# A change to a kernel

A Trainium2 kernel in Tile for eight cores. Each change is traced through the code before it is run; then its result is given, and at the end why.

## The inputs

From the reference program:

~~~python
kernel_name = 'mk_recurrent_d1_jaxref_r8_78caa7'
~~~

The reference program's inputs, by name, type and shape, before any split over the cores:

~~~text
L0_attn_hidden_states: bfloat16 [2, 1024, 512]
L0_attn_in_proj_w: bfloat16 [10304, 512]
L0_attn_conv_weight: bfloat16 [6144, 4]
L0_attn_conv_bias: bfloat16 [6144]
L0_attn_dt_bias: bfloat16 [64]
L0_attn_A_log: bfloat16 [64]
L0_attn_D: bfloat16 [64]
L0_attn_norm_weight: bfloat16 [4096]
L0_attn_out_proj_w: bfloat16 [512, 4096]
L0_ffn_lora_A: bfloat16 [8, 16, 512]
L0_ffn_lora_B: bfloat16 [8, 512, 16]
L0_ffn_W: bfloat16 [512, 512]
L0_ffn_bias: bfloat16 [512]
L0_ffn_lora_weights: bfloat16 [8]
~~~

## The kernel

This version passes the check below.

~~~python
from contextlib import ExitStack
import concourse.bass as bass
from concourse import mybir
from concourse.kernels.custom_comms.mesh import (
    tile_mesh_allgather_device,
    tile_mesh_reducescatter_device,
)
dt = mybir.dt
ALU = mybir.AluOpType
AF = mybir.ActivationFunctionType
BF = dt.bfloat16
F32 = dt.float32
ALL = ("core_a", "core_b", "hbm")
RG = [list(range(8))]
B, L, DM = 2, 1024, 512
NBLK, CPB, Q = 4, 4, 128
LOG_FLOOR = -87.0
NEG = -30000.0
def input_shard_spec():
    return {
        "L0_attn_dt_bias": (ALL,),
        "L0_attn_A_log": (ALL,),
        "L0_attn_D": (ALL,),
        "L0_attn_norm_weight": (ALL,),
        "L0_attn_out_proj_w": (None, ALL),
        "L0_ffn_lora_B": (None, ALL, None),
        "L0_ffn_W": (ALL, None),
        "L0_ffn_bias": (ALL,),
    }
def kernel(tc, ins, outs):
    nc = tc.nc
    V, S, G, T = nc.vector, nc.scalar, nc.gpsimd, nc.tensor
    X = ins["L0_attn_hidden_states"]
    W = ins["L0_attn_in_proj_w"]
    CW, CB_ = ins["L0_attn_conv_weight"], ins["L0_attn_conv_bias"]
    out = outs[0]
    pid = nc.partition_id()
    ET = mybir.EngineType
    with ExitStack() as es:
        cp = es.enter_context(tc.sbuf_pool(name="const", bufs=1))
        wp = es.enter_context(tc.sbuf_pool(name="work", bufs=2))
        kp = es.enter_context(tc.sbuf_pool(name="chunk", bufs=3))
        pmm = es.enter_context(tc.psum_pool(name="pmm", bufs=4))
        psm = es.enter_context(tc.psum_pool(name="psm", bufs=1))
        py = es.enter_context(tc.psum_pool(name="py", bufs=1))
        pos = es.enter_context(tc.psum_pool(name="pos", bufs=1))
        pto = es.enter_context(tc.psum_pool(name="pto", bufs=1))
        xs = [cp.tile([128, CPB, DM], BF, name=f"xs{n}") for n in range(NBLK)]
        xT = [cp.tile([128, CPB * 4, Q], BF, name=f"xT{n}") for n in range(NBLK)]
        wT = {nm: cp.tile([128, 4, r], BF, name=f"wT{nm}") for nm, r in (("c", 128), ("b", 128), ("x", 512), ("z", 512))}
        hb = cp.tile([128, 6, 2, 3 + L], BF, name="hb")
        Gt = cp.tile([128, 16, 128], BF, name="Gt")
        R = cp.tile([128, 8, CPB, 128], BF, name="R")
        ones = cp.tile([128, 128], BF, name="ones")
        mh = cp.tile([128, 4], F32, name="mh")
        eps = cp.tile([128, 1], F32, name="eps")
        sq = cp.tile([128, 512], BF, name="sq")
        w0 = cp.tile([128, 4], F32, name="w0")
        ident = cp.tile([128, 128], BF, name="ident")
        triu = cp.tile([128, 128], BF, name="triu")
        tril = cp.tile([128, 128], BF, name="tril")
        diag = cp.tile([128, 4, 3, 128], BF, name="diag")
        gm = cp.tile([128, 63], BF, name="gm")
        wdf = cp.tile([128, 4, 72], BF, name="wdf")
        Aneg = cp.tile([128, 8], F32, name="Aneg")
        woT = cp.tile([128, 4, DM], BF, name="woT")
        xcol = cp.tile([128, 16, 64], BF, name="xcol")
        Sst = [cp.tile([128, 512], BF, name=f"Sst{i}") for i in range(2)]
        blk = [dict() for _ in range(NBLK)]
        ck = [dict() for _ in range(16)]
        def load_x(n, c0, c1, eng):
            b, hf = divmod(n, 2)
            eng.dma_start(out=xs[n][:, c0:c1],
                          in_=X[b, hf * 512 + c0 * 128:hf * 512 + c1 * 128, :].rearrange("(c p) d -> p c d", p=128))
        def load_wT(nm, off, rows):
            nc.sync.dma_start_transpose(wT[nm][:], W[bass.ds(pid * rows + off, rows), :])
        def small(name, shape, src, eng):
            t = cp.tile(shape, BF, name=name)
            eng.dma_start(out=t[:], in_=src)
            return t
        bc128 = lambda k, w: ins[k][:].unsqueeze(0).broadcast_to([128, w])
        def pool_diag():
            for bk in range(4):
                G.tensor_tensor(out=diag[:, bk], in0=ident[:].unsqueeze(1).broadcast_to([128, 3, 128]),
                                in1=cwx[:, bk, 1:4].unsqueeze(2).broadcast_to([128, 3, 128]), op=ALU.mult)
        def pool_mask():
            G.affine_select(out=gm[:], in_=ones[:, 0:63], compare_op=ALU.is_ge, fill=0.0, base=-2,
                            pattern=[[-2, 63]], channel_multiplier=1)
            for cmp, fill, base, pat, cm in (
                    (ALU.is_ge, 0.0, 0, [[0, 8], [1, 128]], -2),
                    (ALU.is_ge, 0.0, 1, [[0, 8], [-1, 128]], 2),
                    (ALU.not_equal, 1.0, -64, [[-1, 8], [0, 128]], 1),
                    (ALU.not_equal, 1.0, -72, [[-1, 8], [0, 128]], 1)):
                G.affine_select(out=R[:, :, 0, :], in_=R[:, :, 0, :], compare_op=cmp, fill=fill, base=base, pattern=pat, channel_multiplier=cm)
        def prep_small_weights():
            lbT = cp.tile([128, 64], BF, name="lbT")
            pl = psm.tile([128, 512], BF, name="psm")
            T.transpose(pl[:, 0:64], lbs[:].rearrange("o n r -> o (n r)"), ident[0:64, 0:64])
            S.copy(out=lbT[:], in_=pl[:, 0:64])
            pw = pmm.tile([128, 512], F32, name="pmm")
            pwv = pw[:, 0:288].rearrange("p (k o) -> p k o", k=4)
            for k in range(4):
                ks = slice(k * 128, (k + 1) * 128)
                T.matmul(pwv[:, k, 8:72], lhsT=wf_n[:, ks], rhs=ident[0:64, 0:64], start=True, stop=False)
                T.matmul(pwv[:, k, 8:72], lhsT=la_n[:, ks], rhs=lbT[:], start=False, stop=True)
                T.matmul(pwv[:, k, 0:8], lhsT=wdt_n[:, ks], rhs=ident[0:8, 0:8], start=True, stop=True)
            S.copy(out=wdf[:], in_=pwv)
        def ln_stats(n, cs):
            w = len(cs)
            st = wp.tile([128, w, 6], F32, name=f"st{w}")
            mv = wp.tile([128, w, 2], F32, name=f"mv{w}")
            rs = wp.tile([128, w], F32, name=f"rs{w}")
            for i, c in enumerate(cs):
                V.bn_stats(out=st[:, i], in_=xs[n][:, c])
            for i, c in enumerate(cs):
                V.bn_aggr(out=mv[:, i], in_=st[:, i])
            if n < 2:
                S.activation(out=rs[:], in_=mv[:, :, 1], func=AF.Ln, bias=eps[:])
                S.activation(out=rs[:], in_=rs[:], func=AF.Exp, scale=-0.5)
            else:
                V.tensor_scalar(out=rs[:], in0=mv[:, :, 1], scalar1=1e-5, scalar2=None, op0=ALU.add)
                G.tensor_tensor(out=rs[:], in0=rs[:], in1=mh[:, 0:w], op=ALU.pow)
            return n, cs, mv, rs
        def ln_norm(n, cs, mv, rs, only):
            for i, c in enumerate(cs):
                if i in only:
                    V.tensor_scalar(out=xs[n][:, c], in0=xs[n][:, c], scalar1=mv[:, i, 0:1], scalar2=rs[:, i:i + 1],
                                    op0=ALU.subtract, op1=ALU.mult)
        def ln_apply(n, cs, mv, rs, only=range(4)):
            ln_norm(n, cs, mv, rs, only)
            c0, c1 = cs[0], cs[-1] + 1
            nc.sync.dma_start_transpose(xT[n][:, c0 * 4:c1 * 4], xs[n][:, c0:c1].rearrange("p c d -> p (c d)"))
        def xTk(n, k):
            return xT[n][:].rearrange("p (c k) t -> p c k t", k=4)[:, :, k, :]
        def dtffn(n):
            d = blk[n]
            d["v"] = cp.tile([128, CPB, 8], F32, name=f"dtv{n}")
            d["fpre"] = cp.tile([128, CPB, 64], F32, name=f"fpre{n}")
            p = psm.tile([128, 512], F32, name="psm")
            pv = p[:, 0:288].rearrange("p (c o) -> p c o", c=CPB)
            for c in range(CPB):
                for k in range(4):
                    T.matmul(pv[:, c, :], lhsT=xT[n][:, c * 4 + k, :], rhs=wdf[:, k, :], start=(k == 0), stop=(k == 3))
            V.tensor_tensor(out=d["v"][:], in0=pv[:, :, 0:8],
                            in1=dtb[:].unsqueeze(1).broadcast_to([128, CPB, 8]), op=ALU.add)
            V.tensor_tensor(out=d["fpre"][:], in0=pv[:, :, 8:72],
                            in1=fb[:].unsqueeze(1).broadcast_to([128, CPB, 64]), op=ALU.add)
        def nle():
            S.preload_act_table_set("natural_log_exp_and_others")
        def D_neg(n):
            d = blk[n]
            d["na"] = na = cp.tile([128, CPB, 8], F32, name=f"dtna{n}")
            V.scalar_tensor_tensor(out=na[:], in0=d["v"][:], scalar=-1.0, in1=d["v"][:], op0=ALU.mult, op1=ALU.min)
        def D_chain(n, mid=()):
            mid = list(mid)
            step = lambda: mid and mid.pop(0)()
            d = blk[n]
            mk = lambda nm, t=F32: cp.tile([128, CPB, 8], t, name=f"{nm}{n}")
            v, na = d["v"], d["na"]
            S.activation(out=na[:], in_=na[:], func=AF.Exp)
            S.activation(out=na[:], in_=na[:], func=AF.Ln, bias=1.0)
            step()
            d["dt"] = dtp = mk("dtp")
            V.scalar_tensor_tensor(out=dtp[:], in0=v[:], scalar=0.0, in1=na[:], op0=ALU.max, op1=ALU.add)
            step()
            da = mk("da")
            V.tensor_tensor(out=da[:], in0=dtp[:], in1=Aneg[:].unsqueeze(1).broadcast_to([128, CPB, 8]), op=ALU.mult)
            V.tensor_scalar(out=da[:], in0=da[:], scalar1=LOG_FLOOR, scalar2=None, op0=ALU.max)
            step()
            d["dah"] = dah = cp.tile([128, 2, CPB, 8], BF, name=f"dah{n}")
            V.tensor_copy(out=dah[:, 0], in_=da[:])
            V.tensor_tensor(out=dah[:, 1], in0=da[:], in1=dah[:, 0], op=ALU.subtract)
            d["ldt"] = ldt = mk("ldt")
            V.tensor_scalar(out=ldt[:], in0=dtp[:], scalar1=1e-18, scalar2=None, op0=ALU.max)
        def D_ldt(n):
            S.activation(out=blk[n]["ldt"][:], in_=blk[n]["ldt"][:], func=AF.Ln)
        def D_cums(n):
            d = blk[n]
            p = psm.tile([128, 512], F32, name="psm")
            dah = d["dah"]
            W8 = CPB * 8
            for i, m in enumerate((triu, tril, ones)):
                for j in range(2):
                    T.matmul(p[:, i * W8:(i + 1) * W8], lhsT=m[:], rhs=dah[:, j].rearrange("p c h -> p (c h)"),
                             start=(j == 0), stop=(j == 1))
            cv = p[:, 0:W8].rearrange("p (c h) -> p c h", c=CPB)
            gs = Gt[:, n * CPB:(n + 1) * CPB]
            q = d["ldt"]
            V.scalar_tensor_tensor(out=q[:], in0=cv, scalar=-1.0, in1=q[:], op0=ALU.mult, op1=ALU.add)
            V.tensor_scalar(out=gs[:, :, 96:104], in0=cv, scalar1=-1.0, scalar2=None, op0=ALU.mult)
            V.scalar_tensor_tensor(out=gs[:, :, 104:112], in0=cv, scalar=-1.0, in1=gs[:, :, 96:104],
                                   op0=ALU.mult, op1=ALU.subtract)
            V.tensor_copy(out=gs[:, :, 64:72], in_=q[:])
            V.tensor_tensor(out=gs[:, :, 72:80], in0=q[:], in1=gs[:, :, 64:72], op=ALU.subtract)
            d["ewd"] = ewd = cp.tile([128, 3, CPB, 8], F32, name=f"ewd{n}")
            S.activation(out=ewd[:].rearrange("p a c h -> p (a c h)"), in_=p[:, 0:3 * W8], func=AF.Exp)
            d["wdt"] = wdt = cp.tile([128, CPB, 8], BF, name=f"wdt{n}")
            V.tensor_tensor(out=wdt[:], in0=ewd[:, 1], in1=d["dt"][:], op=ALU.mult)
            d["dec"] = dec = cp.tile([128, CPB, 8], BF, name=f"dec{n}")
            V.tensor_copy(out=dec[:], in_=ewd[:, 2])
        def segT(n):
            d = blk[n]
            p = psm.tile([128, CPB, 128], BF, name="psm")
            for c in range(CPB):
                T.transpose(p[:, c, :], Gt[:, n * CPB + c, :], ident[:])
            d["ls"] = ls = wp.tile([128, CPB, 128], BF, name="ls")
            V.tensor_copy(out=ls[:], in_=p[:])
            for i in range(2):
                nc.sync.dma_start(out=R[80 + i:81 + i], in_=ls[96 + 8 * i:104 + 8 * i])
            d["Lm"] = wp.tile([128, CPB, 8, 128], BF, name="Lm")
        def seg(n, q):
            d = blk[n]
            c, i = divmod(q, 2)
            p = pmm.tile([128, 512], F32, name="pmm")
            T.matmul(p[:].rearrange("p (h t) -> p h t", h=4), lhsT=d["ls"][0:82, c, :], rhs=R[0:82, i * 4:(i + 1) * 4, c, :],
                     start=True, stop=True)
            S.activation(out=d["Lm"][:, c, i * 4:(i + 1) * 4, :].rearrange("p h t -> p (h t)"), in_=p[:], func=AF.Exp)
        def inproj(n, i, eng=None):
            b, base = n // 2, (n % 2) * 512
            nm, col = ("x", i) if i < 4 else (("b", 0) if i == 4 else ("c", 0))
            p = pmm.tile([128, 512], F32, name="pmm")
            for k in range(4):
                T.matmul(p[:].rearrange("p (c t) -> p c t", c=CPB), lhsT=wT[nm][:, k, col * 128:(col + 1) * 128],
                         rhs=xTk(n, k), start=(k == 0), stop=(k == 3))
            o = hb[:, i, b, 3 + base:3 + base + 512]
            if eng is V:
                V.tensor_copy(out=o, in_=p[:])
            else:
                S.copy(out=o, in_=p[:])
        def tap0(n, bk):
            b, base = n // 2, (n % 2) * 512
            if "h0" not in blk[n]:
                blk[n]["h0"] = wp.tile([128, 4, 512], BF, name="h0")
            if n == 1:
                S.activation(out=blk[n]["h0"][:, bk], in_=hb[:, bk, b, base:base + 512], func=AF.Identity,
                             scale=w0[:, bk:bk + 1], bias=cbx[:, bk:bk + 1])
            else:
                V.tensor_scalar(out=blk[n]["h0"][:, bk], in0=hb[:, bk, b, base:base + 512], scalar1=cwx[:, bk, 0:1],
                                scalar2=cbx[:, bk:bk + 1], op0=ALU.mult, op1=ALU.add)
        def convbc(n, i, ks=range(4)):
            b, base = n // 2, (n % 2) * 512
            w, bias = (cwB, cbB) if i == 4 else (cwC, cbC)
            if 0 in ks:
                blk[n][f"cv{i}"] = wp.tile([128, 512], F32, name=f"cacc{i}")
            a = blk[n][f"cv{i}"]
            for k in ks:
                src = hb[:, i, b, base + k:base + k + 512]
                if k == 0:
                    V.tensor_scalar(out=a[:], in0=src, scalar1=w[:, 0:1], scalar2=bias[:], op0=ALU.mult, op1=ALU.add)
                else:
                    V.scalar_tensor_tensor(out=a[:], in0=src, scalar=w[:, k:k + 1], in1=a[:], op0=ALU.mult, op1=ALU.add)
        def silubc(n):
            d = blk[n]
            for i, nm in ((4, "Bch"), (5, "Cch")):
                d[nm] = t = wp.tile([128, CPB, 128], BF, name=nm)
                S.activation(out=t[:].rearrange("p c t -> p (c t)"), in_=d[f"cv{i}"][:], func=AF.Silu)
            d["g"] = g = wp.tile([128, CPB, 64], BF, name="g")
            S.activation(out=g[:], in_=d["fpre"][:], func=AF.Silu)
        def btok(n):
            d = blk[n]
            p = psm.tile([128, CPB, 128], BF, name="psm")
            for c in range(CPB):
                T.transpose(p[:, c, :], d["Bch"][:, c, :], ident[:])
            d["Btok"] = t = wp.tile([128, CPB, 128], BF, name="Btok")
            V.tensor_copy(out=t[:], in_=p[:])
        ph = lambda ap: ap.rearrange("s (p h) -> s p h", h=8)
        bc = lambda ap: ap.unsqueeze(1).broadcast_to([128, 64, 8])
        def convx(i):
            n, c = divmod(i, CPB)
            b, base = n // 2, (n % 2) * 512
            p = pmm.tile([128, 512], F32, name="pmm")
            pv = p[:].rearrange("s (p h) -> s h p", h=8)
            o = base + c * 128
            for bk in range(4):
                for k in range(4):
                    lt = blk[n]["h0"][:, bk, c * 128:(c + 1) * 128] if k == 0 else hb[:, bk, b, o + k:o + k + 128]
                    T.matmul(pv[:, 2 * bk:2 * bk + 2, :], lhsT=lt, rhs=ident[:] if k == 0 else diag[:, bk, k - 1, :],
                             start=(k == 0), stop=(k == 3))
            ck[i]["x"] = x = kp.tile([128, 512], BF, name="xc")
            S.activation(out=x[:], in_=p[:], func=AF.Silu)
        def zproj(i):
            n, c = divmod(i, CPB)
            p = pmm.tile([128, 512], F32, name="pmm")
            for k in range(4):
                T.matmul(p[:], lhsT=xT[n][:, c * 4 + k, :], rhs=wT["z"][:, k, :], start=(k == 0), stop=(k == 3))
            ck[i]["sz"] = sz = kp.tile([128, 512], BF, name="sz")
            S.activation(out=sz[:], in_=p[:], func=AF.Silu)
        def xD(i):
            e = ck[i]
            e["xD"] = y = kp.tile([128, 512], BF, name="xD")
            G.tensor_tensor(out=ph(y[:]), in0=ph(e["x"][:]), in1=bc(Db[:]), op=ALU.mult)
        def xw(i):
            n, c = divmod(i, CPB)
            if n % 2 == 1 and c == CPB - 1:
                return
            e = ck[i]
            e["xw"] = y = kp.tile([128, 512], BF, name="xw")
            G.tensor_tensor(out=ph(y[:]), in0=ph(e["x"][:]), in1=bc(blk[n]["wdt"][:, c, :]), op=ALU.mult)
        def cb(i):
            n, c = divmod(i, CPB)
            d, e = blk[n], ck[i]
            p = psm.tile([128, 512], F32, name="psm")
            T.matmul(p[:, 0:128], lhsT=d["Bch"][:, c, :], rhs=d["Cch"][:, c, :], start=True, stop=True)
            cbm = kp.tile([128, 128], BF, name="cbm")
            V.tensor_tensor(out=cbm[:], in0=p[:, 0:128], in1=triu[:], op=ALU.mult)
            M = d["Lm"][:, c]
            V.tensor_tensor(out=M, in0=M, in1=cbm[:].unsqueeze(1).broadcast_to([128, 8, 128]), op=ALU.mult)
        def yoff(i):
            n, c = divmod(i, CPB)
            e = ck[i]
            if n % 2 == 0 and c == 0:
                e["t2"] = e["xD"]
                return
            p = pos.tile([128, 512], F32, name="pos")
            T.matmul(p[:], lhsT=blk[n]["Cch"][:, c, :], rhs=Sst[n // 2][:], start=True, stop=True)
            t1 = kp.tile([128, 512], BF, name="t1")
            V.tensor_tensor(out=ph(t1[:]), in0=ph(p[:]), in1=bc(blk[n]["ewd"][:, 0, c, :]), op=ALU.mult)
            if not (n % 2 == 1 and c == CPB - 1):
                e["sd"] = sd = kp.tile([128, 512], BF, name="sd")
            e["t2"] = t = kp.tile([128, 512], BF, name="t2")
            (V if i == 15 else G).tensor_tensor(out=t[:], in0=t1[:], in1=e["xD"][:], op=ALU.add)
        def sdec(i):
            n, c = divmod(i, CPB)
            if "sd" in ck[i]:
                V.tensor_tensor(out=ph(ck[i]["sd"][:]), in0=ph(Sst[n // 2][:]), in1=bc(blk[n]["dec"][:, c, :]), op=ALU.mult)
        def state(i):
            n, c = divmod(i, CPB)
            e = ck[i]
            St = Sst[n // 2]
            if n % 2 == 1 and c == CPB - 1:
                return
            p = pos.tile([128, 512], F32, name="pos")
            T.matmul(p[:], lhsT=blk[n]["Btok"][:, c, :], rhs=e["xw"][:], start=True, stop=True)
            if n % 2 == 0 and c == 0:
                V.tensor_copy(out=St[:], in_=p[:])
            else:
                V.tensor_tensor(out=St[:], in0=p[:], in1=e["sd"][:], op=ALU.add)
        def ydiag(i):
            n, c = divmod(i, CPB)
            e = ck[i]
            p = py.tile([128, 512], F32, name="py")
            pv = ph(p[:])
            xv = ph(e["x"][:])
            for h in range(8):
                T.matmul(pv[:, :, h], lhsT=blk[n]["Lm"][:, c, h, :], rhs=xv[:, :, h], start=True, stop=True)
            e["p"] = pv
        def ysum(i):
            e = ck[i]
            pv = e["p"]
            e["y"] = y = kp.tile([128, 512], BF, name="y")
            V.tensor_tensor(out=y[:].rearrange("s (h p) -> s p h", h=8), in0=pv, in1=ph(e["t2"][:]), op=ALU.add)
            e["yz"] = yz = kp.tile([128, 512], BF, name="yz")
            V.tensor_tensor(out=yz[:], in0=y[:], in1=e["sz"][:], op=ALU.mult)
        def ynormA(i):
            e = ck[i]
            e["ss"] = ss = kp.tile([128, 1], F32, name="ss")
            S.activation(out=sq[:], in_=e["y"][:], func=AF.Square, accum_out=ss[:])
        def ynormB(i):
            e = ck[i]
            ss = e["ss"]
            V.tensor_scalar(out=ss[:], in0=ss[:], scalar1=1.0 / 512, scalar2=1e-5, op0=ALU.mult, op1=ALU.add)
            e["rr"] = rr = kp.tile([128, 1], F32, name="rr")
            G.tensor_tensor(out=rr[:], in0=ss[:], in1=mh[:, 0:1], op=ALU.pow)
        def yT(i, act):
            e = ck[i]
            p = pto.tile([128, 4, 128], BF, name="pto")
            for k in range(4):
                T.transpose(p[:, k, :], e["yz"][:, k * 128:(k + 1) * 128], ident[:])
            e["yT"] = t = kp.tile([128, 4, 128], BF, name="yT")
            if act:
                S.copy(out=t[:], in_=p[:])
            else:
                V.tensor_copy(out=t[:], in_=p[:])
        def outp(i):
            e = ck[i]
            p = (pto if i < 14 else pmm).tile([128, 512], F32, name="pto" if i < 14 else "pmm")
            for k in range(4):
                T.matmul(p[:], lhsT=e["yT"][:, k, :], rhs=woT[:, k, :], start=(k == 0), stop=(k == 3))
            j, o = piece_of[i]
            if o == 0:
                po_t[j] = wp.tile([128, len(pieces[j]), DM], BF, name="po")
            S.activation(out=po_t[j][:, o, :], in_=p[:], func=AF.Copy, scale=e["rr"][:])
        pieces = [range(0, 4), range(4, 8), range(8, 12), range(12, 15), range(15, 16)]
        piece_of = {}
        for j, r in enumerate(pieces):
            for i in r:
                piece_of[i] = (j, i - r[0])
        po_t = {}
        xch = {}
        def rscat(j):
            r = pieces[j]
            xch[j] = s = cp.tile([128, len(r), 64], BF, name=f"rsout{j}")
            tile_mesh_reducescatter_device(tc, s[:], po_t[j][:], "R p c (S f) -> S p c f", sizes={"S": 8}, replica_groups=RG)
        def gate(j):
            r = pieces[j]
            w = len(r)
            n, c0 = divmod(r[0], CPB)
            xch[j, "o"] = o = cp.tile([128, w, 64], BF, name=f"o{j}")
            V.tensor_tensor(out=o[:], in0=xch[j][:], in1=blk[n]["g"][:, c0:c0 + w], op=ALU.mult)
            V.tensor_tensor(out=o[:], in0=o[:], in1=xcol[:, r[0]:r[0] + w, :], op=ALU.add)
        def gather(j):
            r = pieces[j]
            w = len(r)
            n, c0 = divmod(r[0], CPB)
            f = wp.tile([128, w, 8, 64], BF, name="f")
            tile_mesh_allgather_device(tc, f[:], xch[j, "o"][:], "R p c f -> S p c R f", replica_groups=RG)
            b, t0 = n // 2, (n % 2) * 512 + c0 * 128
            nc.sync.dma_start(out=out[b, t0:t0 + w * 128, :].rearrange("(c p) d -> p c d", p=128),
                              in_=f[:].rearrange("p c r f -> p c (r f)"))
        start = tc.manual_schedule(engines={ET.PE, ET.Activation, ET.Pool, ET.SP, ET.DVE})
        start.__enter__()
        load_x(0, 0, 2, nc.sync)
        load_x(0, 2, 4, nc.sync)
        load_wT("c", 9216, 128)
        load_wT("b", 8192, 128)
        load_wT("x", 4096, 512)
        load_x(1, 0, 4, nc.sync)
        lb_n = small("lb_n", [64, 8, 16], ins["L0_ffn_lora_B"][:, :, :].rearrange("n o r -> o n r"), S)
        lw_b = small("lw_b", [64, 8], ins["L0_ffn_lora_weights"][:].unsqueeze(0).broadcast_to([64, 8]), S)
        wf_n = small("wf_n", [64, DM], ins["L0_ffn_W"][:, :], S)
        nle()
        la_n = small("la_n", [128, DM], ins["L0_ffn_lora_A"][:, :, :].rearrange("n r d -> (n r) d"), S)
        wdt_n = small("wdt_n", [8, DM], W[bass.ds(pid * 8 + 10240, 8), :], S)
        cwC = small("cwC", [128, 4], CW[bass.ds(pid * 128 + 5120, 128), :], G)
        cbC = small("cbC", [128, 1], CB_[bass.ds(pid * 128 + 5120, 128)].unsqueeze(1), G)
        cwB = small("cwB", [128, 4], CW[bass.ds(pid * 128 + 4096, 128), :], G)
        V.memset(ones[:], 1.0)
        V.memset(sq[:], 0.0)
        V.memset(mh[:], -0.5)
        V.memset(eps[:], 1e-5)
        V.memset(hb[:, :, :, 0:3], 0.0)
        V.memset(R[:, :, 0, :], NEG)
        V.memset(Gt[:].rearrange("p c k -> p (c k)").bitcast(dt.uint32), 0)
        V.memset(Gt[:, :, 80:82], -1.0)
        G.affine_select(out=ident[:], in_=ones[:], compare_op=ALU.is_equal, fill=0.0, base=0,
                        pattern=[[-1, 128]], channel_multiplier=1)
        cbB = small("cbB", [128, 1], CB_[bass.ds(pid * 128 + 4096, 128)].unsqueeze(1), G)
        cwx = small("cwx", [128, 4, 4], CW[bass.ds(pid * 512, 512), :].rearrange("(b p) k -> p b k", p=128), G)
        G.affine_select(out=triu[:], in_=ones[:], compare_op=ALU.is_ge, fill=0.0, base=0,
                        pattern=[[1, 128]], channel_multiplier=-1)
        G.affine_select(out=tril[:], in_=ones[:], compare_op=ALU.is_gt, fill=0.0, base=0,
                        pattern=[[-1, 128]], channel_multiplier=1)
        pool_mask()
        cbx = small("cbx", [128, 4], CB_[bass.ds(pid * 512, 512)].rearrange("(b p) -> p b", p=128), G)
        pool_diag()
        a = ln_stats(0, (0, 1))
        b_ = ln_stats(0, (2, 3))
        dtb = small("dtb", [128, 8], bc128("L0_attn_dt_bias", 8), S)
        alog = small("alog", [128, 8], bc128("L0_attn_A_log", 8), S)
        fb = small("fb", [128, 64], bc128("L0_ffn_bias", 64), S)
        ln_apply(*a)
        ln_apply(*b_)
        load_x(2, 0, 4, nc.sync)
        load_wT("z", 0, 512)
        lbs = cp.tile([64, 8, 16], BF, name="lbs")
        V.scalar_tensor_tensor(out=lbs[:], in0=lb_n[:], scalar=2.0,
                               in1=lw_b[:].unsqueeze(2).broadcast_to([64, 8, 16]), op0=ALU.mult, op1=ALU.mult)
        for q in range(18):
            pwarm = pto.tile([128, 512], F32, name="pto") if q == 0 else pwarm
            T.matmul(pwarm[:], lhsT=ones[:], rhs=sq[:], start=True, stop=True)
        prep_small_weights()
        V.tensor_copy(out=Gt[:, :, 0:63], in_=gm[:].unsqueeze(1).broadcast_to([128, 16, 63]))
        V.tensor_scalar(out=Aneg[:], in0=alog[:], scalar1=80.0, scalar2=None, op0=ALU.min)
        S.activation(out=Aneg[:], in_=Aneg[:], func=AF.Exp)
        l1 = ln_stats(1, (0, 1, 2, 3))
        V.tensor_scalar(out=Aneg[:], in0=Aneg[:], scalar1=-1.0, scalar2=None, op0=ALU.mult)
        dtffn(0)
        D_neg(0)
        D_chain(0, [lambda: ln_norm(*l1, (0, 1)), lambda: ln_norm(*l1, (2,)), lambda: ln_apply(*l1, (3,))])
        inproj(0, 5)
        D_ldt(0)
        for c in range(1, CPB):
            V.tensor_copy(out=R[:, :, c, :], in_=R[:, :, 0, :])
        D_cums(0)
        inproj(0, 4)
        segT(0)
        nc.sync.dma_start_transpose(woT[:], ins["L0_attn_out_proj_w"][:, :])
        nw = small("nw", [128, 4], ins["L0_attn_norm_weight"][:].rearrange("(b p) -> p b", p=128), nc.sync)
        Db = small("Db", [128, 8], bc128("L0_attn_D", 8), nc.sync)
        load_x(3, 0, 4, nc.sync)
        G.tensor_tensor(out=woT[:], in0=woT[:], in1=nw[:].unsqueeze(2).broadcast_to([128, 4, 512]), op=ALU.mult)
        inproj(0, 0)
        convbc(0, 5)
        inproj(0, 1)
        inproj(0, 2)
        dtffn(1)
        D_neg(1)
        inproj(0, 3)
        D_chain(1, [lambda: convbc(0, 4, (0,)), lambda: convbc(0, 4, (1,)), lambda: convbc(0, 4, (2,))])
        for b in range(2):
            nc.sync.dma_start(out=xcol[:, b * 8:(b + 1) * 8, :],
                              in_=X[b, :, bass.ds(pid * 64, 64)].rearrange("(c p) o -> p c o", p=128))
        seg(0, 0)
        D_ldt(1)
        seg(0, 1)
        for bk in range(4):
            tap0(0, bk)
        inproj(1, 5)
        D_cums(1)
        convbc(0, 4, (3,))
        seg(0, 2)
        seg(0, 3)
        inproj(1, 4)
        V.tensor_copy(out=w0[:], in_=cwx[:, :, 0])
        l2 = ln_stats(2, (0, 1, 2, 3))
        l3 = ln_stats(3, (0, 1, 2, 3))
        seg(0, 4)
        seg(0, 5)
        inproj(1, 0)
        seg(0, 6)
        seg(0, 7)
        inproj(1, 1)
        inproj(1, 2)
        ln_apply(*l2)
        start.__exit__(None, None, None)
        es.enter_context(tc.manual_schedule(engines={ET.PE, ET.Activation, ET.Pool, ET.SP, ET.DVE}))
        fill = {0: [], 1: [(2, 5)], 2: [(2, 4)], 3: [(2, 0), (2, 1)], 4: [(2, 2)], 5: [(2, 3)], 6: [(3, 5)],
                7: [(3, 4), (3, 0)], 8: [(3, 1)], 9: [(3, 2)], 10: [(3, 3)]}
        bcw = ([(5, (0, 1, 2))], [(5, (3,)), (4, (0, 1))], [(4, (2, 3))], [])
        sg = []
        for s in range(16):
            n, c = divmod(s, CPB)
            i, j, k = s, s - 1, s - 2
            A = i < 16
            Bc = 0 <= j < 16
            Cc = 0 <= k < 16
            nx = n + 1 if A and n + 1 < NBLK else None
            nd = n + 2 if A and n + 2 < NBLK else None
            fl = fill.get(s, [])
            ex = nx is not None and c == 3
            pop = lambda m: [sg.pop(0)() for _ in range(min(m, len(sg)))]
            late = c == 0 and A and n
            if Bc:
                yoff(j)
            pop(1)
            if Cc:
                yT(k, act=not ex)
                ynormB(k)
            if Bc:
                ydiag(j)
            pop(1)
            if s == 0:
                convx(0)
                zproj(0)
                silubc(0)
                xw(0)
                xD(0)
                inproj(1, 3)
            if A:
                cb(i)
            if nx:
                for q in bcw[c]:
                    convbc(nx, *q)
            for jj, r in enumerate(pieces):
                if k == r[-1] + 2:
                    gate(jj)
            if Bc:
                sdec(j)
                state(j)
            pop(1)
            if s == 0:
                btok(0)
            if late:
                outp(k)
                pop(8)
                for q in fl:
                    inproj(*q)
                btok(n)
            if s == 15:
                zproj(i)
            if A and s:
                convx(i)
                xw(i)
                xD(i)
            for jj, r in enumerate(pieces):
                if k == r[-1] + 1:
                    rscat(jj)
                if k == r[-1] + 2:
                    gather(jj)
            if nx and c == 2:
                segT(nx)
            if A and ex:
                zproj(i)
                nle()
                sg = [(lambda q=q, nx=nx: seg(nx, q)) for q in range(8)]
            if ex and nd:
                D_neg(nd)
                D_chain(nd)
            if Bc:
                ysum(j)
            pop(1)
            if Cc and not late:
                outp(k)
            pop(1)
            if A and not ex and 0 < s < 15:
                zproj(i)
            if Bc:
                ynormA(j)
            if nd and c == 2:
                dtffn(nd)
            if ex and nd:
                D_ldt(nd)
            if not late:
                for q in fl[:1]:
                    inproj(*q, eng=V if ex else None)
            if ex:
                pop(2)
            if ex and nd:
                D_cums(nd)
            if not late:
                for q in fl[1:]:
                    inproj(*q, eng=V if ex else None)
            if ex:
                pop(1)
            if nx and c:
                for q in ((), (0, 1), (2, 3), ())[c]:
                    tap0(nx, q)
            if nx and c == 2:
                silubc(nx)
            if s == 0:
                mr = cp.tile([128, 4], F32, name="mr")
                V.scalar_tensor_tensor(out=mr[:], in0=l3[2][:, :, 0], scalar=-1.0, in1=l3[3][:], op0=ALU.mult, op1=ALU.mult)
            if s == 1:
                for q in range(4):
                    S.activation(out=xs[3][:, q], in_=xs[3][:, q], func=AF.Identity, scale=l3[3][:, q:q + 1], bias=mr[:, q:q + 1])
                ln_apply(*l3, only=())
        yoff(15)
        ydiag(15)
        yT(14, act=True)
        ynormB(14)
        ysum(15)
        outp(14)
        rscat(3)
        yT(15, act=False)
        ynormA(15)
        ynormB(15)
        outp(15)
        rscat(4)
        gate(3)
        gather(3)
        gate(4)
        gather(4)
~~~

## The check

Each version is built for the chip and then run in the instruction-level simulator with its race detector on. The run must end, and the outputs must be finite and agree with the reference within bounds. A version can fail by a data race, a semaphore race, a deadlock, NaN or inf, wrong values, a read of memory that it has not written, or a refusal by the build. The simulator fills memory that was never written with NaN and refuses most reads of bytes that still belong to an earlier tile. Tile gives a tile its slot at its first write; tiles of one tag take their slots in the order in which the code first writes them, while other ready work may be reordered; a deadlock over slots is found when the kernel is built. The race detector takes semaphore waits and drains, with what follows from them, as order. Queue order serves between TensorE's matmuls and transposes, except in the row-tile case below; on another engine it does not order a compute instruction's write after an earlier compute instruction's read, whatever the distance. It also counts as data races, when nothing orders them, two engines on one PSUM bank and 32-partition quadrant, reads included; two matmuls from different row tiles of one tiling mode into one bank and quadrant; and two Pool instructions in which different Q7 cores both read or both write the same 16 partitions, the cores being counted from each operand's start partition. A wait on an engine's compute instruction covers its earlier compute instructions. Most reads of SBUF or PSUM bytes last written under another tensor's name are refused, padding included.

## Change 1, to the kernel above

~~~diff
--- before.py
+++ after.py
@@ -1,10 +1,7 @@
 from contextlib import ExitStack
 import concourse.bass as bass
 from concourse import mybir
-from concourse.kernels.custom_comms.mesh import (
-    tile_mesh_allgather_device,
-    tile_mesh_reducescatter_device,
-)
+from concourse.kernels.custom_comms.mesh import tile_mesh_einops_device
 dt = mybir.dt
 ALU = mybir.AluOpType
 AF = mybir.ActivationFunctionType
@@ -254,7 +251,7 @@
             for i, nm in ((4, "Bch"), (5, "Cch")):
                 d[nm] = t = wp.tile([128, CPB, 128], BF, name=nm)
                 S.activation(out=t[:].rearrange("p c t -> p (c t)"), in_=d[f"cv{i}"][:], func=AF.Silu)
-            d["g"] = g = wp.tile([128, CPB, 64], BF, name="g")
+            d["g"] = g = cp.tile([128, CPB, 64], BF, name=f"g{n}")
             S.activation(out=g[:], in_=d["fpre"][:], func=AF.Silu)
         def btok(n):
             d = blk[n]
@@ -387,10 +384,11 @@
                 piece_of[i] = (j, i - r[0])
         po_t = {}
         xch = {}
-        def rscat(j):
+        def rscat(j, stream=None):
             r = pieces[j]
             xch[j] = s = cp.tile([128, len(r), 64], BF, name=f"rsout{j}")
-            tile_mesh_reducescatter_device(tc, s[:], po_t[j][:], "R p c (S f) -> S p c f", sizes={"S": 8}, replica_groups=RG)
+            tile_mesh_einops_device(tc, s[:], po_t[j][:], reduce="R p c (S f) -> S p c f", op=ALU.add, sizes={"S": 8},
+                                    replica_groups=RG, stream=stream)
         def gate(j):
             r = pieces[j]
             w = len(r)
@@ -398,12 +396,12 @@
             xch[j, "o"] = o = cp.tile([128, w, 64], BF, name=f"o{j}")
             V.tensor_tensor(out=o[:], in0=xch[j][:], in1=blk[n]["g"][:, c0:c0 + w], op=ALU.mult)
             V.tensor_tensor(out=o[:], in0=o[:], in1=xcol[:, r[0]:r[0] + w, :], op=ALU.add)
-        def gather(j):
+        def gather(j, stream=None):
             r = pieces[j]
             w = len(r)
             n, c0 = divmod(r[0], CPB)
             f = wp.tile([128, w, 8, 64], BF, name="f")
-            tile_mesh_allgather_device(tc, f[:], xch[j, "o"][:], "R p c f -> S p c R f", replica_groups=RG)
+            tile_mesh_einops_device(tc, f[:], xch[j, "o"][:], repeat="R p c f -> S p c R f", replica_groups=RG, stream=stream)
             b, t0 = n // 2, (n % 2) * 512 + c0 * 128
             nc.sync.dma_start(out=out[b, t0:t0 + w * 128, :].rearrange("(c p) d -> p c d", p=128),
                               in_=f[:].rearrange("p c r f -> p c (r f)"))
@@ -496,11 +494,11 @@
         for bk in range(4):
             tap0(0, bk)
         inproj(1, 5)
-        D_cums(1)
         convbc(0, 4, (3,))
         seg(0, 2)
         seg(0, 3)
         inproj(1, 4)
+        D_cums(1)
         V.tensor_copy(out=w0[:], in_=cwx[:, :, 0])
         l2 = ln_stats(2, (0, 1, 2, 3))
         l3 = ln_stats(3, (0, 1, 2, 3))
@@ -548,18 +546,15 @@
                 inproj(1, 3)
             if A:
                 cb(i)
+                if s == 0:
+                    btok(0)
             if nx:
                 for q in bcw[c]:
                     convbc(nx, *q)
-            for jj, r in enumerate(pieces):
-                if k == r[-1] + 2:
-                    gate(jj)
             if Bc:
                 sdec(j)
                 state(j)
             pop(1)
-            if s == 0:
-                btok(0)
             if late:
                 outp(k)
                 pop(8)
@@ -575,7 +570,7 @@
             for jj, r in enumerate(pieces):
                 if k == r[-1] + 1:
                     rscat(jj)
-                if k == r[-1] + 2:
+                if k == r[-1] + 3:
                     gather(jj)
             if nx and c == 2:
                 segT(nx)
@@ -596,6 +591,9 @@
                 zproj(i)
             if Bc:
                 ynormA(j)
+            for jj, r in enumerate(pieces):
+                if k == r[-1] + 2:
+                    gate(jj)
             if nd and c == 2:
                 dtffn(nd)
             if ex and nd:
@@ -617,26 +615,26 @@
                     tap0(nx, q)
             if nx and c == 2:
                 silubc(nx)
-            if s == 0:
-                mr = cp.tile([128, 4], F32, name="mr")
-                V.scalar_tensor_tensor(out=mr[:], in0=l3[2][:, :, 0], scalar=-1.0, in1=l3[3][:], op0=ALU.mult, op1=ALU.mult)
-            if s == 1:
-                for q in range(4):
-                    S.activation(out=xs[3][:, q], in_=xs[3][:, q], func=AF.Identity, scale=l3[3][:, q:q + 1], bias=mr[:, q:q + 1])
+            if s in (1, 2):
+                for q in (2 * s - 2, 2 * s - 1):
+                    G.tensor_scalar(out=xs[3][:, q], in0=xs[3][:, q], scalar1=l3[2][:, q, 0:1], scalar2=l3[3][:, q:q + 1],
+                                    op0=ALU.subtract, op1=ALU.mult)
+            if s == 2:
                 ln_apply(*l3, only=())
         yoff(15)
         ydiag(15)
+        gather(2)
         yT(14, act=True)
         ynormB(14)
         ysum(15)
+        ynormA(15)
         outp(14)
+        ynormB(15)
         rscat(3)
         yT(15, act=False)
-        ynormA(15)
-        ynormB(15)
         outp(15)
-        rscat(4)
+        rscat(4, stream=1)
         gate(3)
         gather(3)
         gate(4)
-        gather(4)
+        gather(4, stream=1)
~~~

### Trace

1. The diff, hunk by hunk.
- Import: the two mesh wrappers become `tile_mesh_einops_device`.
- `silubc`: `g` moves from pool `work` (one tag, two slots) to `const`, names `g0`..`g3`.
- `rscat`, `gather`: new call with `reduce=`/`repeat=` and a `stream` argument.
- Prologue: `D_cums(1)` moves after `inproj(1, 4)`; tag `psm`, tiles `ewd1`, `wdt1`, `dec1`, `Gt[:, 4:8]`.
- Loop: `btok(0)` moves directly after `cb(0)`; tag `psm`, tile `Btok`.
- Loop: `gate` moves after `ynormA`; `gather` fires one trip later.
- `xs[3]` normalisation moves from ScalarE with `mr` to Pool `tensor_scalar`, over s=1 and s=2; the transpose moves to s=2.
- Tail: `gather(2)` added, `ynormA(15)` and `ynormB(15)` earlier, piece 4 on `stream=1`.

2. `g`. Is each tile written before `gate` reads it? `silubc(0)` runs at s=0, and `silubc(nx)` at c==2: s=2, 6, 10 for blocks 1, 2, 3. Gates of pieces 0, 1, 2 fall at s=7, 11, 15 and those of 3, 4 in the tail. With the old two slots, `g2` at s=6 took the slot of `g0`, still awaiting its gate at s=7. Four separate tiles remove that dependency, which matters now that the gate is later still. The space is 4 × 512 B in place of 2 × 512 B, so 1 KiB of growth, less the small slot of `mr`.

3. Collective triggers. Piece 0 ends at 3: `rscat(0)` at k=4 (s=6), `gate(0)` at k=5 (s=7), `gather(0)` at k=6 (s=8). Piece 1 ends at 7: s=10, 11, 12. Piece 2 ends at 11: s=14, 15, and the gather would need s=16, which the loop never reaches. Is that gather lost? The tail's `gather(2)` supplies it. Piece 3 would need k=15 or more, while k stops at 13, so its calls stay in the tail. Every piece has one scatter, one gate and one gather, in that order.

4. Slots of `po`. Piece j is first written at `o == 0`: s=2, 6, 10, 14 and `outp(15)`. The third takes piece 0's slot, read by `rscat(0)` at s=6. The fourth takes piece 1's, read at s=10; the fifth takes piece 2's, read at s=14. Each reader is issued before the writer that reuses its slot.

5. Slots of `f`. Gathers run 0, 1, 2, 3, 4 on two slots. Gather 3 reuses the slot of gather 1, and gather 4 that of gather 2; both output DMAs are issued earlier. How the collective tells peers that a slot is free lies in its body, which is not printed.

6. Does `gate` later in the trip close a cycle? At s=7 DVE runs `D_chain(3)`, `ysum(6)`, then `gate(0)`, and only afterwards `D_cums(3)`. `gate(0)` needs `rscat(0)`, which needs `outp(0)`..`outp(3)`; the last is at s=5. None of these needs a DVE instruction placed after the gate. At s=15, `gate(2)` needs `outp(11)` from s=13. No cycle appears in the printed lines.

7. `D_cums(1)`. Its inputs: `dah` from `D_chain(1)`, and `ldt` after `D_ldt(1)`, both still earlier. Tag `psm` has one slot; its order is `segT(0)`, `dtffn(1)`, `D_cums(1)`, `cb(0)`, and nothing between the old and new place uses `psm`. On PE, `seg(0, 2)`, `seg(0, 3)` and `inproj(1, 4)` now precede the sums; their `pmm` banks are drained by ACT, which reaches those evacuations before the `ewd` Exp. The readers of `Gt[:, 4:8]` come in `segT(1)` at s=2, and `wdt1`, `dec1`, `ewd1` are wanted from block 1 on. The order holds.

8. `btok(0)`. It reads `Bch`, written by `silubc(0)` in the preceding `s == 0` block. `cb(0)` writes `psm` and DVE reads it into `cbm`; the transposes then take the slot. DVE's next item in `cb` needs `Lm` and `cbm` only, all from earlier ACT and DVE work. `Btok` is first read by `state(0)` at s=1.

9. Pool normalisation. s=1 gives q = 0, 1; s=2 gives q = 2, 3, so all four chunks are covered before `ln_apply(*l3, only=())`, whose transpose spans chunks 0 to 3. The formula is (x − mean)·rs, the same as `ln_norm`; the old `scale` plus `mr` equals it algebraically. Operands are bf16 SBUF data with fp32 `[128, 1]` columns of `l3[2]` (`mv`) and `l3[3]` (`rs`). Nothing is in PSUM, which the Trainium skill forbids to GpSimd.

10. Could different Q7 cores meet on these bytes? Every operand starts at partition 0 with 128 partitions, so core k keeps to its own 16. The scalars come from DVE `bn_aggr` and an earlier Pool `pow`, and `bn_stats` reads `xs[3]` on DVE before: plain tile accesses that Tile orders. Slots `mv4`/`rs4` go l1, l2, l3 with no fourth user. Removing `mr` removes its only reader too.

11. Is `xT[3]` still in time? Its first readers are `dtffn(3)` and `inproj(3, 5)` at s=6, behind the s=2 transpose. The Trainium skill warns that crossbar transposes must be kept apart from remote writes; the first collective is at s=6, behind the s=2 transpose, and Tile serialises transposes against remote-DMA sends.

12. Tail. `ynormA(15)` follows `ysum(15)`, which writes `y`. ACT order is the `yT(14)` copy, Square of 15, `outp(14)`; DVE order is `ynormB(14)`, `ysum(15)`, `ynormB(15)`. Square waits on `ysum(15)`, which waits on `ydiag(15)` and `yoff(15)`, both ahead on PE. `ynormB(15)` waits on Square, with no return edge. Tags `ss`, `rr`, `y` have three slots and at most two live here. `pto` is freed by the ACT copy before `yT(15)`.

13. Streams. `rscat(4, stream=1)` may overlap `gather(3)` on the default stream. Their data tiles differ: `po` slot 0 and `rsout4` against `o3` and `f` slot 1. Within stream 1, `gather(4)` needs `gate(4)`, which needs `rscat(4)`. Semaphores and any staging per stream are in lines left out.

14. Weighing. No printed line gives an unordered access, a slot cycle or an unwritten read. The riskiest new access is the Pool in-place write of `xs[3]` ahead of the moved transpose; the `if s == 2:` line placed after the loop over q closes it. The remaining doubt is the unprinted collective with its second stream. The forecast is a pass.

Verdict before the run: it passes the check (chance of passing: 79 in 100).

### Result

The version passed the check.

## Why change 1 passed

A near version deadlocked:

~~~text
concourse.bass_interp.DeadlockException: Deadlock detected!
Tile g_1290 (needed by I-1291, InstActivation from kernel.py::255) is waiting for a slot of tag 'g' (without tag= or offset=, a tile's tag is its name) of pool 'work' (bufs=2); all of that tag's slots are held by g_604, g_823.
Tile pmm_1392 (needed by I-1393, InstMatmult from kernel.py::220) is waiting for a slot of tag 'pmm' (without tag= or offset=, a tile's tag is its name) of pool 'pmm' (bufs=4); all of that tag's slots are held by pmm_1327, pmm_1348, pmm_1374, pmm_1383.
If the tiles on a line above must be live at the same time, raise bufs= for their tag or give some of them another tag.
[cut]
~~~

From that version to this one:

~~~diff
--- before.py
+++ after.py
@@ -252,5 +252,5 @@
                 d[nm] = t = wp.tile([128, CPB, 128], BF, name=nm)
                 S.activation(out=t[:].rearrange("p c t -> p (c t)"), in_=d[f"cv{i}"][:], func=AF.Silu)
-            d["g"] = g = wp.tile([128, CPB, 64], BF, name="g")
+            d["g"] = g = cp.tile([128, CPB, 64], BF, name=f"g{n}")
             S.activation(out=g[:], in_=d["fpre"][:], func=AF.Silu)
         def btok(n):
~~~

The risky edit is the later `gate`. `gate(0)` now runs on DVE at s=7 after `D_chain(3)` and `ysum(6)`, and it is the only reader of block 0's `g`. The third `g`, block 2's, is written on ACT by `silubc(2)` at s=6.

In the near version `g` was still `wp.tile(..., name="g")` with `bufs=2`, and the message shows it: `g_1290` waits while `g_604` and `g_823` hold both slots. By write order these are likely blocks 2, 0 and 1.

The ring, as the code gives it: ACT stands at `g` until `gate(0)` has read the old one. DVE cannot reach `gate(0)` before `D_chain(3)`, whose `dtp` reads `na` after the ACT `Exp` and `Ln`. Those stand behind `g` on ACT, because `manual_schedule` lists both engines and so keeps their written order. The `pmm_1392` line is likely a consequence: ACT no longer empties those banks.

`cp.tile([128, CPB, 64], BF, name=f"g{n}")` gives each block its own tile, so ACT waits for no gate. In the kernel before the change two slots sufficed because `gate` stood before `D_chain` in the trip. The rule, a tag's slot is reused only after its old tile's last reader, is what the message reports.

The trace in hindsight. Step 2 decided it: it saw that block 2's `g` "took the slot of `g0`, still awaiting its gate at s=7" and that four tiles remove this. Step 6 listed `D_chain(3)` ahead of `gate(0)` on DVE, but neither step joined the two into the ring through ACT's `Exp`, and step 14 named the Pool write of `xs[3]` as the riskiest place instead.

Steps 5 and 13 rested on the unprinted collective body; the pass settles in the simulator that slot reuse of `f` and `stream=1` on piece 4 raise no fault there, and nothing about a chip (not run).

To carry over. When a tile's last reader moves later on an engine whose order is fixed by hand, check whether the next writer of that tag's slot stands, on another engine, ahead of something the reader's engine must wait for first.
